# A change to a kernel

A Trainium2 kernel in raw Bass. Each change is traced through the code before it is run; then its result is given, and at the end why.

## The inputs

From the reference program:

~~~python
kernel_name = 'mk_xattn_seq_d2_seqx_r2_c2e7a7'
~~~

The reference program's inputs, by name, type and shape:

~~~text
x: float32 [16, 256, 2048]
ctx_4096: float32 [16, 256, 2048]
mask_Bx1x4096_ff1: float32 [16, 1, 2048]
L0_xattn_Wq: float32 [256, 256]
L0_xattn_bq: float32 [256]
L0_xattn_Wk: float32 [256, 256]
L0_xattn_bk: float32 [256]
L0_xattn_Wv: float32 [256, 256]
L0_xattn_bv: float32 [256]
L0_xattn_Wo: float32 [256, 256]
L0_xattn_bo: float32 [256]
L0_xattn_gn_w: float32 [256]
L0_xattn_gn_b: float32 [256]
L1_xattn_W_in: float32 [768, 256]
L1_xattn_b_in: float32 [768]
L1_xattn_W_out: float32 [256, 256]
L1_xattn_b_out: float32 [256]
~~~

## The kernel

This version passes the check below. Parts that the changes do not touch are left out, as marked.

~~~python
import concourse.bass as bass
from concourse import mybir
from contextlib import ExitStack
F32 = mybir.dt.float32
F32R = mybir.dt.float32r
BF16 = mybir.dt.bfloat16
ALU = mybir.AluOpType
ACT = mybir.ActivationFunctionType
AX = mybir.AxisListType
P = 128
SAMPLES, E, L = 16, 256, 2048
HEADS, CHUNK, DH = 8, 64, 32
HALVES = E // P
BT = 512
BLOCKS = L // BT
PAIRS = BT // P
SLOTS = BLOCKS * PAIRS
HP = HEADS // 2
RING = 4
LAG = 2
EPS = 1e-5
NEG = -1e9
SCALE0 = 1.0 / E ** 0.5
SCALE1 = 1.0 / DH ** 0.5
OFF_HEAD = -3e38
Q_W, K_W, V_W, O_W = range(4)
C_IDENT, C_HEAD, C_RESID, C_MEAN, C_NEG = 0, P, 2 * P, 2 * P + 2 * E, 3 * P + 2 * E
C_ALL = C_NEG + P
V_BQ0, V_BV0, V_BO0, V_GW, V_GB, V_BQ1, V_BK1, V_BV1, V_BO1 = range(9)
S_SPLIT_T, S_GRAM, S_HL, S_HLT, S_SUM, S_T1, S_SC, S_U, S_M, S_X, S_MX = 0, 1, 4, 5, 6, 7, 8, 10, 11, 11, 12
T_X1, T_Z, T_Z_STATS, T_STAT, T_FINAL, T_STORE = 1, 3, 4, 8, 9, 9
def build(nc, x, ctx, ctx_t, mask, w0, w1, cols, bk0, consts, out):
    x_d = x.rearrange("n (h p) t -> n p h t", p=P)
    y_d = ctx.rearrange("n (h p) t -> n p h t", p=P)
    yt_d = ctx_t.rearrange("n (l p) c -> n p l c", p=P)
    mask_rows_d = mask.rearrange("n a (r c k) -> n (a c) r k", c=2, k=CHUNK)
    out_d = out.rearrange("n (h p) t -> n p h t", p=P)
    es = ExitStack()
    with es:
        def sb(name, shape, dt=F32):
            return es.enter_context(nc.sbuf_tensor(name, shape, dt))
        def sem(name):
            return es.enter_context(nc.semaphore(name))
        cst = sb("cst", [P, C_ALL])
        ident, head_mask = cst[:, C_IDENT:C_IDENT + P], cst[:, C_HEAD:C_HEAD + P]
        resid = cst[:, C_RESID:C_RESID + 2 * E].rearrange("p (j o) -> p j o", j=HALVES)
        mean_mat = cst[:, C_MEAN:C_MEAN + P]
        neg_sel = sb("neg_sel", [P, P], BF16)
        w0_sb = sb("w0_sb", [P, 4, HALVES, E])
        w1_hi = sb("w1_hi", [P, 4, HALVES, E], F32R)
        w1_lo = sb("w1_lo", [P, 4, HALVES, E], F32R)
        col = sb("col", [P, 9, HALVES])
        bk_row = sb("bk_row", [P, E])
        bk_l = sb("bk_l", [P, E])
        c1 = sb("c1", [P, HALVES])
        y_raw = sb("y_raw", [P, 2, HALVES, BT])
        yt_raw = sb("yt_raw", [P, 2, PAIRS, E])
        x_raw = sb("x_raw", [P, 2, HALVES, BT])
# ... lines 59 to 61 left out
        y_lo = sb("y_lo", [P, 2, HALVES, BT], F32R)
        yt_hl = sb("yt_hl", [P, PAIRS, 2, E], F32R)
        x_hi = sb("x_hi", [P, HALVES, BT], F32R)
        x_lo = sb("x_lo", [P, HALVES, BT], F32R)
        att_hi = sb("att_hi", [P, 2, HALVES, BT], F32R)
        att_lo = sb("att_lo", [P, 2, HALVES, BT], F32R)
        k_s = sb("k_s", [P, HALVES, 2, PAIRS * CHUNK])
        q_st = sb("q_st", [P, 2, HP, PAIRS, 2, CHUNK])
        k_bd = sb("k_bd", [P, 2, HP, 2, PAIRS * CHUNK])
        v_bd = sb("v_bd", [P, 2, PAIRS, 2, HP, 2, DH])
        blocked = sb("blocked", [P, 2, PAIRS, CHUNK], BF16)
        prob = sb("prob", [P, RING, HEADS, CHUNK])
        prob_t = sb("prob_t", [P, 2, HP, P])
        row_max = sb("row_max", [P, RING, HEADS])
        row_sum = sb("row_sum", [P, RING, HEADS])
        row_inv = sb("row_inv", [P, RING, HEADS])
        y_sums = sb("y_sums", [P, HALVES, BLOCKS])
        y_sum = sb("y_sum", [P, HALVES])
# ... lines 80 to 101 left out
        gn = sb("gn", [P, 2, HALVES])
        z_stats = sb("z_stats", [P, HALVES, BLOCKS, 6])
        z_mv = sb("z_mv", [P, HALVES, 2])
        z_var = sb("z_var", [P, HALVES])
        z_rstd = sb("z_rstd", [P, HALVES])
        z_shift = sb("z_shift", [P, HALVES])
        s_ps = [es.enter_context(nc.psum_tensor(f"s_ps{i}", [P, 512], F32)) for i in range(2)]
        pt_ps = es.enter_context(nc.psum_tensor("pt_ps", [P, HP, P], F32))
        av_ps = es.enter_context(nc.psum_tensor("av_ps", [P, HALVES, P], F32))
        pj_ps = [es.enter_context(nc.psum_tensor(f"pj_ps{i}", [P, 512], F32)) for i in range(2)]
        l0_ps = [es.enter_context(nc.psum_tensor(f"l0_ps{i}", [P, 512], F32)) for i in range(2)]
        weights_in = sem("weights_in")
        zeroed = sem("zeroed")
        consts_done = sem("consts_done")
        w_hi_done = sem("w_hi_done")
        w_lo_done = sem("w_lo_done")
        c1_ready = sem("c1_ready")
        y_in = [sem(f"y_in{i}") for i in range(2)]
        yt_in = [sem(f"yt_in{i}") for i in range(2)]
        x_in = [sem(f"x_in{i}") for i in range(2)]
        mask_b_in = [sem(f"mask_b_in{i}") for i in range(2)]
        mask_r_in = [sem(f"mask_r_in{i}") for i in range(2)]
        k_moved = [sem(f"k_moved{i}") for i in range(2)]
        y_hi_done, y_lo_done = sem("y_hi_done"), sem("y_lo_done")
        yt_hi_done, yt_lo_done = sem("yt_hi_done"), sem("yt_lo_done")
        x_hi_done, x_lo_done = sem("x_hi_done"), sem("x_lo_done")
        blocked_done = sem("blocked_done")
        scores_ready, max_done, shifted = sem("scores_ready"), sem("max_done"), sem("shifted")
        exp_done, sum_done, inv_done = sem("exp_done"), sem("sum_done"), sem("inv_done")
        probs_done, transposed, pt_copied = sem("probs_done"), sem("transposed"), sem("pt_copied")
        av_ready, att_hi_done, att_lo_done = sem("av_ready"), sem("att_hi_done"), sem("att_lo_done")
        qkv_ready, qkv_copied = sem("qkv_ready"), sem("qkv_copied")
# ... lines 134 to 149 left out
        def count(n, per, i, inc=1):
            return n * (per * inc) + (i + 1) * inc
        def exists(n, per, i):
            return not isinstance(n, int) or n * per + i >= 0
        def over_samples(eng, body):
            body(0, True, False)
            with eng.Fori(1, SAMPLES - 1) as n:
                body(n, False, False)
            body(SAMPLES - 1, False, True)
        block = es.enter_context(nc.Block())
        @block.sync
        def _(sp):
            def load_y(n, b):
                if exists(n, 4, b - 2):
                    sp.wait_ge(y_hi_done, count(n, 4, b - 2))
                if exists(n, 4, b - 2):
                    sp.wait_ge(y_lo_done, count(n, 4, b - 2))
                sp.dma_start(y_raw[:, b % 2], y_d[n + b // 4][:, :, (b % 4) * BT:(b % 4 + 1) * BT]).then_inc(y_in[b % 2], 16)
            def load_yt(n, q):
                if exists(n, 4, q - 2):
                    sp.wait_ge(yt_hi_done, count(n, 4, q - 2))
                if exists(n, 4, q - 2):
                    sp.wait_ge(yt_lo_done, count(n, 4, q - 2))
                sp.dma_start(yt_raw[:, q % 2], yt_d[n + q // 4][:, (q % 4) * PAIRS:(q % 4 + 1) * PAIRS, :]).then_inc(yt_in[q % 2], 16)
            def load_x(n, q):
                if exists(n, 4, q - 2):
                    sp.wait_ge(x_hi_done, count(n, 4, q - 2))
                if exists(n, 4, q - 2):
                    sp.wait_ge(x_lo_done, count(n, 4, q - 2))
                sp.dma_start(x_raw[:, q % 2], x_d[n + q // 4][:, :, (q % 4) * BT:(q % 4 + 1) * BT]).then_inc(x_in[q % 2], 16)
            def load_mask_b(n, b):
                if exists(n, 8, 2 * (b - 2) + 1):
                    sp.wait_ge(u_done, count(n, 8, 2 * (b - 2) + 1))
                sp.dma_start(mask_b[:, b % 2], mask[n][:, b * BT:(b + 1) * BT].to_broadcast([P, BT])).then_inc(mask_b_in[b % 2], 16)
            def load_mask_r(n, b):
                if exists(n, 4, b - 2):
                    sp.wait_ge(blocked_done, count(n, 4, b - 2))
                for part in range(3):
                    sp.dma_start(mask_r[2 * part:2 * part + 2, b % 2],
                                 mask_rows_d[n + b // 4][:, (b % 4) * PAIRS:(b % 4 + 1) * PAIRS, :]).then_inc(mask_r_in[b % 2], 16)
            def move_k(n, b):
                sp.wait_ge(qkv_copied, count(n, 24, 6 * b + 3))
                for par in range(2):
                    for h in range(2):
                        for c in range(2):
                            sp.dma_start(k_bd[64 * c + 32 * h:64 * c + 32 * h + 32, b % 2, par::2, h, :],
                                         k_s[64 * par + 32 * h:64 * par + 32 * h + 32, :, c, :]).then_inc(k_moved[b % 2], 16)
            def store(n, q):
                sp.wait_ge(final_done, count(n, 4, q))
                sp.dma_start(out_d[n][:, :, q * BT:(q + 1) * BT], o_sb[:, :, q * BT:(q + 1) * BT]).then_inc(stored, 16)
            load_y(0, 0)
            load_mask_r(0, 0)
            sp.dma_start(cst[:, :], consts).then_inc(weights_in, 16)
            sp.dma_start(col[:, :, :], cols).then_inc(weights_in, 16)
            sp.dma_start(u_sb[:, :, :], w1).then_inc(weights_in, 16)
            load_y(0, 1)
            load_yt(0, 0)
            load_yt(0, 1)
            sp.dma_start(w0_sb[:, :, :, :], w0).then_inc(weights_in, 16)
            sp.dma_start(bk_row[:, :], bk0.to_broadcast([P, E])).then_inc(weights_in, 16)
            load_mask_r(0, 1)
            load_y(0, 2)
            load_x(0, 0)
            load_x(0, 1)
            sp.wait_ge(zeroed, 3)
            move_k(0, 0)
            def body(n, first, last):
                for s in range(SLOTS):
                    b, j = divmod(s, PAIRS)
                    if j == 0:
                        if not (last and b + 3 >= BLOCKS):
                            load_y(n, b + 3)
                        load_mask_b(n, b)
                        if not (last and b + 2 >= BLOCKS):
                            load_mask_r(n, b + 2)
                    for start, load in ((S_SPLIT_T + 1, load_yt), (S_X + 1, load_x)):
                        q = s - start + 2
                        if 2 <= q < 6 and not (last and q >= 4):
                            load(n, q)
                    if j == 1 and not (last and b + 1 >= BLOCKS):
                        move_k(n, b + 1)
                    if not first and T_STORE <= s < T_STORE + 2:
                        for q in (2 * (s - T_STORE), 2 * (s - T_STORE) + 1):
                            store(n - 1, q)
            over_samples(sp, body)
            for q in range(BLOCKS):
                store(SAMPLES - 1, q)
            sp.wait_ge(stored, 16 * BLOCKS * SAMPLES)
        @block.tensor
        def _(pe):
            mm = nc.tensor.matmul
            def three_pass(dst, parts):
                todo = [(lh[a], rh[c]) for lh, rh in parts for a, c in ((0, 0), (0, 1), (1, 0))]
                for i, (lhs, rhs) in enumerate(todo):
                    last = mm(dst, lhs, rhs, start=i == 0, stop=i == len(todo) - 1)
                return last
            def scores(n, s):
                b, j = divmod(s, PAIRS)
                if j == 0:
                    pe.wait_ge(qkv_copied, count(n, 24, 6 * b + 1))
                    pe.wait_ge(k_moved[b % 2], count(n, 2, b // 2, 8 * 16))
                    pe.wait_ge(blocked_done, count(n, 4, b))
                if exists(n, 16, s - 2):
                    pe.wait_ge(shifted, count(n, 16, s - 2))
                dst = s_ps[s % 2]
                mm(dst[:, :].rearrange("p (h k) -> p h k", h=HEADS), neg_sel[:, :],
                   blocked[:, b % 2, j, :].unsqueeze(1).to_broadcast([P, HEADS, CHUNK]), start=True, stop=False)
                for hp in range(HP):
                    last = mm(dst[:, hp * P:(hp + 1) * P].rearrange("p (h k) -> p h k", h=2),
                              q_st[:, b % 2, hp, j, :, :].rearrange("p c q -> p (c q)"),
                              k_bd[:, b % 2, hp, :, j * CHUNK:(j + 1) * CHUNK], start=False, stop=hp == HP - 1)
                last.then_inc(scores_ready, 1)
            def transpose(n, s):
                pe.wait_ge(probs_done, count(n, 16, s))
                if exists(n, 16, s - 1):
                    pe.wait_ge(pt_copied, count(n, 16, s - 1))
                for hp in range(HP):
                    last = nc.tensor.transpose(pt_ps[:, hp, :], prob[:, s % RING, 2 * hp:2 * hp + 2, :].rearrange("p h k -> p (h k)"), ident)
                last.then_inc(transposed, 1)
            def values(n, s):
                b, j = divmod(s, PAIRS)
                pe.wait_ge(qkv_copied, count(n, 24, 6 * b + 5))
                pe.wait_ge(pt_copied, count(n, 16, s))
                if exists(n, 16, s - 1):
                    pe.wait_ge(att_lo_done, count(n, 16, s - 1))
                for hp in (0, 2, 1, 3):
                    for c in range(2):
                        w = v_bd[:, b % 2, j, c, hp, :, :].rearrange("p h d -> p (h d)")
                        last = mm(av_ps[64 * (hp % 2):64 * (hp % 2) + 64, hp // 2, c * CHUNK:(c + 1) * CHUNK], w,
                                  prob_t[:, s % 2, hp, c * CHUNK:(c + 1) * CHUNK], start=True, stop=True)
                last.then_inc(av_ready, 1)
            def wpair(which, i, o0, on):
                return w1_hi[:, which, i, o0:o0 + on], w1_lo[:, which, i, o0:o0 + on]
            def qk(n, b, which, g):
                bank = g
                if which == Q_W and g == 0:
                    pe.wait_ge(y_hi_done, count(n, 4, b))
                    pe.wait_ge(y_lo_done, count(n, 4, b))
                    if exists(n, 24, 6 * (b - 1) + 5):
                        pe.wait_ge(qkv_copied, count(n, 24, 6 * (b - 1) + 5))
                elif which == Q_W:
                    if exists(n, 8, 2 * (b - 3) + 1):
                        pe.wait_ge(u_done, count(n, 8, 2 * (b - 3) + 1))
                else:
                    pe.wait_ge(qkv_copied, count(n, 24, 6 * b + g))
                three_pass(pj_ps[bank][:, :], [(wpair(which, i, g * P, P), (y_hi[:, b % 2, i, :], y_lo[:, b % 2, i, :]))
                                               for i in range(HALVES)]).then_inc(qkv_ready, 1)
            def v(n, b, m):
                pe.wait_ge(qkv_copied, count(n, 24, 6 * b + (2 if m == 0 else 4)))
                for t in range(2):
                    cut = slice((2 * m + t) * P, (2 * m + t + 1) * P)
                    last = three_pass(pj_ps[0][:, t * E:(t + 1) * E],
                                      [((y_hi[:, b % 2, i, cut], y_lo[:, b % 2, i, cut]), wpair(V_W, i, 0, E)) for i in range(HALVES)])
                last.then_inc(qkv_ready, 1)
# ... lines 304 to 374 left out
            def mean_over_partitions(n):
                pe.wait_ge(o_aggr, count(n, 1, 0))
                mm(l0_ps[0][:, 0:1], mean_mat, o_mv[:, 0:1], start=True, stop=True).then_inc(mean_ready, 1)
            def variance_over_partitions(n):
                pe.wait_ge(dev_done, count(n, 1, 0))
                mm(l0_ps[0][:, 1:2], mean_mat, o_dev[:, 1:2], start=True, stop=True).then_inc(var_ready, 1)
            pe.wait_ge(weights_in, 5 * 16)
            w_raw = u_sb[:, :, :].rearrange("p h t -> p (h t)")[:, 0:4 * HALVES * E].rearrange("p (w h o) -> p w h o", w=4, h=HALVES)
# ... lines 383 to 389 left out
            for g in range(2):
                qk(0, 0, Q_W, g)
            for g in range(2):
                qk(0, 0, K_W, g)
            for m in range(2):
                v(0, 0, m)
            pe.wait_ge(zeroed, 3)
            def body(n, first, last):
                for s in range(SLOTS):
                    b, j = divmod(s, PAIRS)
                    scores(n, s)
                    if not (first and s < LAG):
                        transpose(n, s - LAG)
                    if s == 0 and not first:
                        mean_over_partitions(n - 1)
                    if S_GRAM <= s < S_GRAM + BLOCKS:
                        gram_part(n, s - S_GRAM)
                    if S_MX <= s < S_MX + BLOCKS:
                        layer0_output(n, s - S_MX)
                    ahead = not (last and b + 1 >= BLOCKS)
                    if ahead and j < 2:
                        for g in range(2):
                            qk(n, b + 1, (Q_W, K_W)[j], g)
                    elif ahead:
                        v(n, b + 1, j - 2)
                    layer0(n, s)
                    if j >= 2 and not (first and b == 0):
                        wout(n, b - 1, j - 2)
                    if not (first and s < LAG):
                        values(n, s - LAG)
                    if s == 0 and not first:
                        variance_over_partitions(n - 1)
# ... lines 422 to 431 left out
        def _(act):
            copy = nc.scalar.copy
            def split_y(n, b):
                act.wait_ge(y_in[b % 2], count(n, 2, b // 2, 16))
                if exists(n, 24, 6 * (b - 2) + 5):
                    act.wait_ge(qkv_ready, count(n, 24, 6 * (b - 2) + 5))
                if b % 4 == 0:
                    if exists(n, 1, b // 4 - 1):
                        act.wait_ge(y_sum_done, count(n, 1, b // 4 - 1))
                for i in range(HALVES):
                    last = nc.scalar.activation(y_hi[:, b % 2, i, :], y_raw[:, b % 2, i, :], ACT.Copy,
                                                accum_out=y_sums[:, i, b % 4:b % 4 + 1])
                last.then_inc(y_hi_done, 1)
            def split_yt(n, q):
                act.wait_ge(yt_in[q % 2], count(n, 2, q // 2, 16))
                if exists(n, 4, q - 1):
                    act.wait_ge(gram_ready, count(n, 4, q - 1))
                copy(yt_hl[:, :, 0, :], yt_raw[:, q % 2]).then_inc(yt_hi_done, 1)
            def split_x(n, q):
                act.wait_ge(x_in[q % 2], count(n, 2, q // 2, 16))
                if exists(n, 8, 2 * (q - 1) + 1):
                    act.wait_ge(mx_ready, count(n, 8, 2 * (q - 1) + 1))
                copy(x_hi[:, :, :], x_raw[:, q % 2]).then_inc(x_hi_done, 1)
            def copy_q(n, b, g):
                act.wait_ge(qkv_ready, count(n, 24, 6 * b + g))
                if g == 0:
                    if exists(n, 16, 4 * (b - 2) + 3):
                        act.wait_ge(scores_ready, count(n, 16, 4 * (b - 2) + 3))
                for par in range(2):
                    rows = slice(64 * par, 64 * par + 64)
                    for c in range(2):
                        last = nc.scalar.activation(q_st[64 * c:64 * c + 64, b % 2, 2 * g + par, :, c, :],
                                                    pj_ps[g][rows, :].rearrange("p (r c k) -> p r c k", c=2, k=CHUNK)[:, :, c, :],
                                                    ACT.Identity, bias=col[rows, V_BQ1, g:g + 1])
                last.then_inc(qkv_copied, 1)
            def copy_k(n, b, g):
                act.wait_ge(qkv_ready, count(n, 24, 6 * b + 2 + g))
                if g == 0:
                    if exists(n, 2, (b - 1) // 2):
                        act.wait_ge(k_moved[(b - 1) % 2], count(n, 2, (b - 1) // 2, 16 * 8))
                nc.scalar.activation(k_s[:, g, :, :].rearrange("p c (r k) -> p r c k", k=CHUNK),
                                     pj_ps[g][:, :].rearrange("p (r c k) -> p r c k", c=2, k=CHUNK), ACT.Identity,
                                     bias=col[:, V_BK1, g:g + 1]).then_inc(qkv_copied, 1)
            def copy_v(n, b, m):
                act.wait_ge(qkv_ready, count(n, 24, 6 * b + 4 + m))
                if m == 0:
                    if exists(n, 16, 4 * (b - 2) + 3):
                        act.wait_ge(av_ready, count(n, 16, 4 * (b - 2) + 3))
                for c in range(2):
                    src = pj_ps[0][64 * c:64 * c + 64, :].rearrange("p (t q h d) -> p t q h d", t=2, q=HP, h=2)
                    for h in range(2):
                        last = copy(v_bd[64 * h:64 * h + 64, b % 2, 2 * m:2 * m + 2, c, :, h, :], src[:, :, :, h, :])
                last.then_inc(qkv_copied, 1)
            def copy_pt(n, s):
                act.wait_ge(transposed, count(n, 16, s))
                if exists(n, 16, s - 2):
                    act.wait_ge(av_ready, count(n, 16, s - 2))
                copy(prob_t[:, s % 2], pt_ps[:, :, :]).then_inc(pt_copied, 1)
            def exponents(n, s):
                act.wait_ge(shifted, count(n, 16, s))
                nc.scalar.activation(prob[:, s % RING], prob[:, s % RING], ACT.Exp, scale=SCALE1).then_inc(exp_done, 1)
            def group_normed(n, q):
                if q == 0:
                    act.wait_ge(gn_done, count(n, 1, 0))
                act.wait_ge(o_stats_done, count(n, 8, 2 * q + 1))
                for o in range(HALVES):
                    cut = o_sb[:, o, q * BT:(q + 1) * BT]
                    last = nc.scalar.activation(cut, cut, ACT.Identity, scale=gn[:, 0, o:o + 1], bias=gn[:, 1, o:o + 1])
                last.then_inc(x1_done, 1)
            def copy_att(n, s):
                b, j = divmod(s, PAIRS)
                act.wait_ge(av_ready, count(n, 16, s))
                if j == 0:
                    if exists(n, 8, 2 * (b - 2) + 1):
                        act.wait_ge(wout_ready, count(n, 8, 2 * (b - 2) + 1))
                copy(att_hi[:, b % 2, :, j * P:(j + 1) * P], av_ps[:, :, :]).then_inc(att_hi_done, 1)
            def layer0_exponents(n):
                act.wait_ge(a0_shift, count(n, 1, 0))
                for i in range(HALVES):
                    last = nc.scalar.activation(a0[:, i, :], a0[:, i, :], ACT.Exp, bias=a0_max[:, i:i + 1], scale=SCALE0,
                                                accum_out=a0_sum[:, i:i + 1])
                last.then_inc(a0_exp, 1)
            def copy_output(n, q):
                if q == 0:
                    if exists(n - 1, 4, 3):
                        act.wait_ge(stored, count(n - 1, 4, 3, 16))
                for o in range(HALVES):
                    act.wait_ge(mx_ready, count(n, 8, 2 * q + o))
                    nc.scalar.activation(o_sb[:, o, q * BT:(q + 1) * BT], l0_ps[o][:, :], ACT.Identity,
                                         bias=o_bias[:, o:o + 1]).then_inc(o_copied, 1)
            def copy_hl(n):
                act.wait_ge(gram_ready, count(n, 4, 3))
                for i in range(HALVES):
                    last = copy(hl[:, i, :], l0_ps[i][:, E:2 * E])
                last.then_inc(hl_copied, 1)
            def copy_u0(n):
                act.wait_ge(u0_ready, count(n, 1, 0))
                copy(u0[:, :, :], l0_ps[1][:, :].rearrange("p (i o) -> p i o", i=HALVES)).then_inc(u0_copied, 1)
            act.wait_ge(weights_in, 5 * 16)
            w_raw = u_sb[:, :, :].rearrange("p h t -> p (h t)")[:, 0:4 * HALVES * E]
            copy(w1_hi[:, :, :, :].rearrange("p w h o -> p (w h o)"), w_raw).then_inc(w_hi_done, 1)
            nc.scalar.mul(bk_l[:, :], bk_row[:, :], float(L)).then_inc(consts_done, 1)
            split_y(0, 0)
            split_y(0, 1)
            act.wait_ge(zeroed, 3)
            for g in range(2):
                copy_q(0, 0, g)
            for g in range(2):
                copy_k(0, 0, g)
            for m in range(2):
                copy_v(0, 0, m)
            def body(n, first, last):
                for s in range(SLOTS):
                    b, j = divmod(s, PAIRS)
                    if not (first and s < LAG):
                        copy_pt(n, s - LAG)
                    if s == S_HL:
                        copy_hl(n)
                    if s == S_SC + 1:
                        layer0_exponents(n)
                    if S_MX <= s < S_MX + BLOCKS:
                        copy_output(n, s - S_MX)
                    if S_X <= s < S_X + BLOCKS:
                        split_x(n, s - S_X)
                    if S_SPLIT_T <= s < S_SPLIT_T + BLOCKS:
                        split_yt(n, s - S_SPLIT_T)
                    ahead = not (last and b + 1 >= BLOCKS)
                    if ahead and j < 2:
                        for g in range(2):
                            (copy_q, copy_k)[j](n, b + 1, g)
                    elif ahead:
                        copy_v(n, b + 1, j - 2)
                    exponents(n, s)
                    if not (first and s < LAG):
                        copy_att(n, s - LAG)
                    if j == 1 and not (last and b + 2 >= BLOCKS):
                        split_y(n, b + 2)
                    if s == S_U:
                        copy_u0(n)
                    if not first and T_X1 <= s < T_X1 + BLOCKS:
                        group_normed(n - 1, s - T_X1)
# ... lines 573 to 579 left out
        def _(dve):
            tt, stt = nc.vector.tensor_tensor, nc.vector.scalar_tensor_tensor
            def split_y(n, b):
                dve.wait_ge(y_hi_done, count(n, 4, b))
                tt(y_lo[:, b % 2], y_raw[:, b % 2], y_hi[:, b % 2], ALU.subtract).then_inc(y_lo_done, 1)
            def split_yt(n, q):
                dve.wait_ge(yt_hi_done, count(n, 4, q))
                tt(yt_hl[:, :, 1, :], yt_raw[:, q % 2], yt_hl[:, :, 0, :], ALU.subtract).then_inc(yt_lo_done, 1)
            def split_x(n, q):
                dve.wait_ge(x_hi_done, count(n, 4, q))
                tt(x_lo[:, :, :], x_raw[:, q % 2], x_hi[:, :, :], ALU.subtract).then_inc(x_lo_done, 1)
            def flags(n, b):
                dve.wait_ge(mask_r_in[b % 2], count(n, 2, b // 2, 3 * 16))
                if exists(n, 16, 4 * (b - 2) + 3):
                    dve.wait_ge(scores_ready, count(n, 16, 4 * (b - 2) + 3))
                nc.vector.tensor_scalar(blocked[0:6, b % 2], mask_r[:, b % 2], 0.0, None, ALU.is_le).then_inc(blocked_done, 1)
            def shift(n, s):
                dve.wait_ge(scores_ready, count(n, 16, s))
                src = s_ps[s % 2][:, :].rearrange("p (h k) -> p h k", h=HEADS)
                nc.vector.tensor_reduce(row_max[:, s % RING, :], src, AX.X, ALU.max).then_inc(max_done, 1)
                dve.wait_ge(max_done, count(n, 16, s))
                if exists(n, 16, s - RING):
                    dve.wait_ge(transposed, count(n, 16, s - RING))
                tt(prob[:, s % RING], src, row_max[:, s % RING, :].unsqueeze(2).to_broadcast([P, HEADS, CHUNK]),
                   ALU.subtract).then_inc(shifted, 1)
            def sums(n, s):
                dve.wait_ge(exp_done, count(n, 16, s))
                nc.vector.tensor_reduce(row_sum[:, s % RING, :], prob[:, s % RING], AX.X, ALU.add).then_inc(sum_done, 1)
                dve.wait_ge(sum_done, count(n, 16, s))
                if exists(n, 16, s - RING):
                    dve.wait_ge(probs_done, count(n, 16, s - RING))
                nc.vector.reciprocal(row_inv[:, s % RING, :], row_sum[:, s % RING, :]).then_inc(inv_done, 1)
            def att_low(n, s):
                b, j = divmod(s, PAIRS)
                dve.wait_ge(att_hi_done, count(n, 16, s))
                cut = slice(j * P, (j + 1) * P)
                tt(att_lo[:, b % 2, :, cut], av_ps[:, :, :], att_hi[:, b % 2, :, cut], ALU.subtract).then_inc(att_lo_done, 1)
            def branch(n, b, o):
                dve.wait_ge(wout_ready, count(n, 8, 2 * b + o))
                if o == 0:
                    dve.wait_ge(mask_b_in[b % 2], count(n, 2, b // 2, 16))
                stt(out=u_sb[:, o, (b % 4) * BT:(b % 4 + 1) * BT], in0=pj_ps[1][:, :], scalar=c1[:, o:o + 1], in1=mask_b[:, b % 2, :],
                    op0=ALU.add, op1=ALU.mult).then_inc(u_done, 1)
            def layer0(n, s):
                if s == S_HL:
# ... lines 625 to 628 left out
                elif s == S_HLT:
                    dve.wait_ge(hlt_ready, count(n, 1, 0))
                    tt(gram[:, :, :], l0_ps[0][:, :].rearrange("p (i c) -> p i c", i=HALVES), gram[:, :, :], ALU.add).then_inc(gram_done, 1)
                elif s == S_SUM:
                    dve.wait_ge(y_hi_done, count(n, 4, 3))
# ... lines 634 to 668 left out
            def layer0_normalize(n):
                dve.wait_ge(a0_exp, count(n, 1, 0))
                nc.vector.reciprocal(a0_sum[:, :], a0_sum[:, :]).then_inc(a0_step, 1)
                dve.wait_ge(a0_step, count(n, 4, 3))
                tt(a0[:, :, :], a0[:, :, :], a0_sum[:, :].unsqueeze(2).to_broadcast([P, HALVES, P]), ALU.mult).then_inc(a0_done, 1)
            def group_mean(n):
                dve.wait_ge(o_stats_done, count(n, 8, 7))
                nc.vector.tensor_copy(carrier[:, 0:1], ident[:, 0:1])
                nc.vector.bn_aggr(o_mv[:, :], o_stats[:, :, :].rearrange("p a b -> p (a b)")).then_inc(o_aggr, 1)
            def group_deviation(n):
                dve.wait_ge(mean_ready, count(n, 1, 0))
                dve.wait_ge(o_aggr, count(n, 1, 0))
                nc.vector.tensor_copy(o_mu[:, :], l0_ps[0][:, 0:1])
                tt(o_dev[:, 0:1], o_mv[:, 0:1], l0_ps[0][:, 0:1], ALU.subtract).then_inc(dev_step, 1)
                dve.wait_ge(dev_step, count(n, 1, 0))
                stt(out=o_dev[:, 1:2], in0=o_dev[:, 0:1], scalar=o_dev[:, 0:1], in1=o_mv[:, 1:2], op0=ALU.mult, op1=ALU.add).then_inc(dev_done, 1)
            def group_variance(n):
                dve.wait_ge(var_ready, count(n, 1, 0))
                nc.vector.tensor_scalar(o_var[:, :], l0_ps[0][:, 1:2], EPS, None, ALU.add).then_inc(gn_step, 1)
            def stats_of_z(n, q):
                dve.wait_ge(z_done, count(n, 4, q))
                for o in range(HALVES):
                    nc.vector.bn_stats(z_stats[:, o, q, :], o_sb[:, o, q * BT:(q + 1) * BT]).then_inc(z_stats_done, 1)
            def instance_norm(n):
                dve.wait_ge(z_stats_done, count(n, 8, 7))
                nc.vector.tensor_copy(carrier[:, 0:1], ident[:, 0:1])
                for o in range(HALVES):
                    last = nc.vector.bn_aggr(z_mv[:, o, :], z_stats[:, o, :, :].rearrange("p a b -> p (a b)"))
                last.then_inc(z_step, 1)
                dve.wait_ge(z_step, count(n, 1, 0))
                nc.vector.tensor_scalar(z_var[:, :], z_mv[:, :, 1], EPS, None, ALU.add).then_inc(z_norm_step, 1)
            def result(n, q):
                if q == 0:
                    dve.wait_ge(z_norm_done, count(n, 1, 0))
                for o in range(HALVES):
                    cut = o_sb[:, o, q * BT:(q + 1) * BT]
                    last = nc.vector.tensor_scalar(cut, cut, z_rstd[:, o:o + 1], z_shift[:, o:o + 1], ALU.mult, ALU.subtract)
                last.then_inc(final_done, 1)
            nc.vector.memset(blocked[:, :, :, :], 0.0).then_inc(blocked_zero, 1)
            nc.vector.memset(q_st[:, :, :, :, :, :], 0.0).then_inc(zeroed, 1)
            dve.wait_ge(blocked_zero, 1)
            flags(0, 0)
            dve.wait_ge(weights_in, 5 * 16)
            nc.vector.tensor_copy(neg_sel[:, :], cst[:, C_NEG:C_NEG + P])
            dve.wait_ge(c1_ready, 1)
            tt(c1[:, :], l0_ps[0][:, 0:HALVES], col[:, V_BO1, :], ALU.add).then_inc(c1_done, 1)
            dve.wait_ge(w_hi_done, 1)
            w_raw = u_sb[:, :, :].rearrange("p h t -> p (h t)")[:, 0:4 * HALVES * E]
            tt(w1_lo[:, :, :, :].rearrange("p w h o -> p (w h o)"), w_raw, w1_hi[:, :, :, :].rearrange("p w h o -> p (w h o)"),
               ALU.subtract).then_inc(w_lo_done, 1)
            split_y(0, 0)
# ... lines 720 to 722 left out
            def body(n, first, last):
                for s in range(SLOTS):
                    b, j = divmod(s, PAIRS)
                    if not (first and s < LAG + 1):
                        att_low(n, s - LAG - 1)
                    if j == 3 and not (first and b == 0):
                        branch(n, b - 1, 0)
                    if j == 0 and not (first and b < 2):
                        branch(n, b - 2, 1)
                    if not (first and s == 0):
                        sums(n, s - 1)
                    shift(n, s)
                    if s == 0 and not first:
                        group_deviation(n - 1)
                    if S_X <= s < S_X + BLOCKS:
                        split_x(n, s - S_X)
                    if S_SPLIT_T <= s < S_SPLIT_T + BLOCKS:
                        split_yt(n, s - S_SPLIT_T)
                    if j == 0 and not (last and b + 1 >= BLOCKS):
                        flags(n, b + 1)
                    if s == 0 and not first:
                        group_variance(n - 1)
                    if not first and T_Z_STATS <= s < T_Z_STATS + BLOCKS:
                        stats_of_z(n - 1, s - T_Z_STATS)
                    if not first and s == T_STAT:
                        instance_norm(n - 1)
                    if not first and T_FINAL <= s < T_FINAL + 2:
                        for q in (2 * (s - T_FINAL), 2 * (s - T_FINAL) + 1):
                            result(n - 1, q)
                    if s == S_SC + 1:
                        layer0_normalize(n)
                    if j == 1 and not (last and b + 2 >= BLOCKS):
                        split_y(n, b + 2)
                    layer0(n, s)
                group_mean(n)
# ... lines 758 to 771 left out
            for q in range(BLOCKS):
                result(n, q)
        @block.gpsimd
        def _(pool):
            def scale_probs(n, s):
                pool.wait_ge(inv_done, count(n, 16, s))
                nc.gpsimd.tensor_tensor(prob[:, s % RING], prob[:, s % RING], row_inv[:, s % RING, :].unsqueeze(2).to_broadcast([P, HEADS, CHUNK]),
                                        ALU.mult).then_inc(probs_done, 1)
            def group_norm(n):
                pool.wait_ge(gn_step, count(n, 1, 0))
                nc.gpsimd.tensor_tensor(o_rstd[:, :], o_var[:, :], power[:, 0:1], ALU.pow).then_inc(gn_step2, 1)
                pool.wait_ge(gn_step2, count(n, 3, 0))
                nc.gpsimd.tensor_tensor(gn[:, 0, :], col[:, V_GW, :], o_rstd[:, 0:1].to_broadcast([P, HALVES]), ALU.mult).then_inc(gn_step2, 1)
                pool.wait_ge(gn_step2, count(n, 3, 1))
                nc.gpsimd.tensor_tensor(gn[:, 1, :], gn[:, 0, :], o_mu[:, 0:1].to_broadcast([P, HALVES]), ALU.mult).then_inc(gn_step2, 1)
                pool.wait_ge(gn_step2, count(n, 3, 2))
                nc.gpsimd.tensor_tensor(gn[:, 1, :], col[:, V_GB, :], gn[:, 1, :], ALU.subtract).then_inc(gn_done, 1)
            def join(n, q):
                pool.wait_ge(x1_done, count(n, 4, q))
                pool.wait_ge(u_done, count(n, 8, 2 * q + 1))
                cut = slice(q * BT, (q + 1) * BT)
                nc.gpsimd.tensor_tensor(o_sb[:, :, cut], o_sb[:, :, cut], u_sb[:, :, cut], ALU.add).then_inc(z_done, 1)
            def instance_norm(n):
                pool.wait_ge(z_norm_step, count(n, 1, 0))
                nc.gpsimd.tensor_tensor(z_rstd[:, :], z_var[:, :], power[:, :], ALU.pow).then_inc(z_rstd_done, 1)
                pool.wait_ge(z_rstd_done, count(n, 1, 0))
                nc.gpsimd.tensor_tensor(z_shift[:, :], z_mv[:, :, 0], z_rstd[:, :], ALU.mult).then_inc(z_norm_done, 1)
            nc.gpsimd.memset(power[:, :], -0.5).then_inc(power_set, 1)
            nc.gpsimd.memset(v_bd[:, :, :, :, :, :, :], 0.0).then_inc(zeroed, 1)
            nc.gpsimd.memset(k_bd[:, :, :, :, :], 0.0).then_inc(zeroed, 1)
            def body(n, first, last):
                for s in range(SLOTS):
                    if not (first and s == 0):
                        scale_probs(n, s - 1)
                    if s == 0 and not first:
                        group_norm(n - 1)
                    if not first and T_Z <= s < T_Z + BLOCKS:
                        join(n - 1, s - T_Z)
                    if s == T_STAT and not first:
                        instance_norm(n - 1)
            pool.wait_ge(power_set, 1)
            over_samples(pool, body)
            scale_probs(SAMPLES - 1, SLOTS - 1)
            group_norm(SAMPLES - 1)
            for q in range(BLOCKS):
                join(SAMPLES - 1, q)
            instance_norm(SAMPLES - 1)
def kernel(x, ctx_4096, mask_Bx1x4096_ff1, L0_xattn_Wq, L0_xattn_bq, L0_xattn_Wk, L0_xattn_bk, L0_xattn_Wv, L0_xattn_bv,
# ... lines 820 to 824 left out
    def halves(w):
        return np.asarray(w).reshape(HALVES, P, -1).transpose(1, 0, 2)
# ... lines 827 to 829 left out
                   halves(np.asarray(L0_xattn_Wo).T)], axis=1)
    w1 = np.zeros((P, HALVES * L), np.float32)
    w1[:, :4 * HALVES * E] = np.stack([halves(w_in[:E].T), halves(w_in[E:2 * E].T), halves(w_in[2 * E:].T),
                                       halves(np.asarray(L1_xattn_W_out).T)], axis=1).reshape(P, -1)
    cols = np.stack([halves(v)[:, :, 0] for v in (L0_xattn_bq, L0_xattn_bv, L0_xattn_bo, L0_xattn_gn_w, L0_xattn_gn_b,
                                                  b_in[:E], b_in[E:2 * E], b_in[2 * E:], L1_xattn_b_out)], axis=1)
    consts = np.zeros((P, C_ALL), np.float32)
    consts[:, C_IDENT:C_IDENT + P] = np.eye(P)
    consts[:, C_HEAD:C_HEAD + P] = np.where(np.arange(P)[:, None] // DH == np.arange(P)[None, :] // DH, 0.0, OFF_HEAD)
    for j in range(HALVES):
        consts[:, C_RESID + j * E + j * P:C_RESID + j * E + (j + 1) * P] = np.eye(P)
    consts[:, C_MEAN:C_MEAN + P] = 1.0 / P
    rest = np.float32(NEG / SCALE1)
# ... lines 843 to 854 left out
    for name, a in given.items():
        arrays[f"in_{name}"] = np.ascontiguousarray(a)
        args[name] = nc.dram_tensor(f"in_{name}", a.shape, mybir.dt.float32, kind="ExternalInput").ap()
    args["out"] = nc.dram_tensor("out_z", (SAMPLES, E, L), mybir.dt.float32, kind="ExternalOutput").ap()
# ... lines 859 to 861 left out
~~~

## The check

Each version is built for the chip and then run in the instruction-level simulator with its race detector on. The run must end, and the outputs must be finite and agree with the reference within bounds. A version can fail by a data race, a semaphore race, a deadlock, NaN or inf, wrong values, a read of memory that it has not written, or a refusal by the build. The simulator fills memory that was never written with NaN and refuses most reads of bytes that still belong to an earlier tile. The race detector takes semaphore waits and drains, with what follows from them, as order. Queue order serves between TensorE's matmuls and transposes, except in the row-tile case below; on another engine it does not order a compute instruction's write after an earlier compute instruction's read, whatever the distance. It also counts as data races, when nothing orders them, two engines on one PSUM bank and 32-partition quadrant, reads included; two matmuls from different row tiles of one tiling mode into one bank and quadrant; and two Pool instructions in which different Q7 cores both read or both write the same 16 partitions, the cores being counted from each operand's start partition. A wait on an engine's compute instruction covers its earlier compute instructions. Most reads of SBUF or PSUM bytes last written under another tensor's name are refused, padding included.

## Change 1, to the kernel above

~~~diff
--- before.py
+++ after.py
@@ -27,6 +27,9 @@
 C_IDENT, C_HEAD, C_RESID, C_MEAN, C_NEG = 0, P, 2 * P, 2 * P + 2 * E, 3 * P + 2 * E
 C_ALL = C_NEG + P
 V_BQ0, V_BV0, V_BO0, V_GW, V_GB, V_BQ1, V_BK1, V_BV1, V_BO1 = range(9)
+V_BK1_H = (V_BK1, 9)
+V_SEL = 10
+V_ALL = 11
 S_SPLIT_T, S_GRAM, S_HL, S_HLT, S_SUM, S_T1, S_SC, S_U, S_M, S_X, S_MX = 0, 1, 4, 5, 6, 7, 8, 10, 11, 11, 12
 T_X1, T_Z, T_Z_STATS, T_STAT, T_FINAL, T_STORE = 1, 3, 4, 8, 9, 9
 def build(nc, x, ctx, ctx_t, mask, w0, w1, cols, bk0, consts, out):
@@ -49,7 +52,7 @@
         w0_sb = sb("w0_sb", [P, 4, HALVES, E])
         w1_hi = sb("w1_hi", [P, 4, HALVES, E], F32R)
         w1_lo = sb("w1_lo", [P, 4, HALVES, E], F32R)
-        col = sb("col", [P, 9, HALVES])
+        col = sb("col", [P, V_ALL, HALVES])
         bk_row = sb("bk_row", [P, E])
         bk_l = sb("bk_l", [P, E])
         c1 = sb("c1", [P, HALVES])
@@ -65,12 +68,11 @@
         x_lo = sb("x_lo", [P, HALVES, BT], F32R)
         att_hi = sb("att_hi", [P, 2, HALVES, BT], F32R)
         att_lo = sb("att_lo", [P, 2, HALVES, BT], F32R)
-        k_s = sb("k_s", [P, HALVES, 2, PAIRS * CHUNK])
-        q_st = sb("q_st", [P, 2, HP, PAIRS, 2, CHUNK])
-        k_bd = sb("k_bd", [P, 2, HP, 2, PAIRS * CHUNK])
+        q_s = sb("q_s", [P, 2, HALVES, BT])
+        k_bd = sb("k_bd", [P, 2, HALVES, 2, BT])
         v_bd = sb("v_bd", [P, 2, PAIRS, 2, HP, 2, DH])
         blocked = sb("blocked", [P, 2, PAIRS, CHUNK], BF16)
-        prob = sb("prob", [P, RING, HEADS, CHUNK])
+        prob = sb("prob", [P, RING, 2, HALVES, 2, CHUNK])
         prob_t = sb("prob_t", [P, 2, HP, P])
         row_max = sb("row_max", [P, RING, HEADS])
         row_sum = sb("row_sum", [P, RING, HEADS])
@@ -105,7 +107,7 @@
         z_var = sb("z_var", [P, HALVES])
         z_rstd = sb("z_rstd", [P, HALVES])
         z_shift = sb("z_shift", [P, HALVES])
-        s_ps = [es.enter_context(nc.psum_tensor(f"s_ps{i}", [P, 512], F32)) for i in range(2)]
+        s_ps = es.enter_context(nc.psum_tensor("s_ps", [P, 2, 2, HALVES, 2, CHUNK], F32))
         pt_ps = es.enter_context(nc.psum_tensor("pt_ps", [P, HP, P], F32))
         av_ps = es.enter_context(nc.psum_tensor("av_ps", [P, HALVES, P], F32))
         pj_ps = [es.enter_context(nc.psum_tensor(f"pj_ps{i}", [P, 512], F32)) for i in range(2)]
@@ -121,7 +123,6 @@
         x_in = [sem(f"x_in{i}") for i in range(2)]
         mask_b_in = [sem(f"mask_b_in{i}") for i in range(2)]
         mask_r_in = [sem(f"mask_r_in{i}") for i in range(2)]
-        k_moved = [sem(f"k_moved{i}") for i in range(2)]
         y_hi_done, y_lo_done = sem("y_hi_done"), sem("y_lo_done")
         yt_hi_done, yt_lo_done = sem("yt_hi_done"), sem("yt_lo_done")
         x_hi_done, x_lo_done = sem("x_hi_done"), sem("x_lo_done")
@@ -187,13 +188,6 @@
                 for part in range(3):
                     sp.dma_start(mask_r[2 * part:2 * part + 2, b % 2],
                                  mask_rows_d[n + b // 4][:, (b % 4) * PAIRS:(b % 4 + 1) * PAIRS, :]).then_inc(mask_r_in[b % 2], 16)
-            def move_k(n, b):
-                sp.wait_ge(qkv_copied, count(n, 24, 6 * b + 3))
-                for par in range(2):
-                    for h in range(2):
-                        for c in range(2):
-                            sp.dma_start(k_bd[64 * c + 32 * h:64 * c + 32 * h + 32, b % 2, par::2, h, :],
-                                         k_s[64 * par + 32 * h:64 * par + 32 * h + 32, :, c, :]).then_inc(k_moved[b % 2], 16)
             def store(n, q):
                 sp.wait_ge(final_done, count(n, 4, q))
                 sp.dma_start(out_d[n][:, :, q * BT:(q + 1) * BT], o_sb[:, :, q * BT:(q + 1) * BT]).then_inc(stored, 16)
@@ -211,8 +205,6 @@
             load_y(0, 2)
             load_x(0, 0)
             load_x(0, 1)
-            sp.wait_ge(zeroed, 3)
-            move_k(0, 0)
             def body(n, first, last):
                 for s in range(SLOTS):
                     b, j = divmod(s, PAIRS)
@@ -226,8 +218,6 @@
                         q = s - start + 2
                         if 2 <= q < 6 and not (last and q >= 4):
                             load(n, q)
-                    if j == 1 and not (last and b + 1 >= BLOCKS):
-                        move_k(n, b + 1)
                     if not first and T_STORE <= s < T_STORE + 2:
                         for q in (2 * (s - T_STORE), 2 * (s - T_STORE) + 1):
                             store(n - 1, q)
@@ -246,25 +236,26 @@
             def scores(n, s):
                 b, j = divmod(s, PAIRS)
                 if j == 0:
-                    pe.wait_ge(qkv_copied, count(n, 24, 6 * b + 1))
-                    pe.wait_ge(k_moved[b % 2], count(n, 2, b // 2, 8 * 16))
+                    pe.wait_ge(qkv_copied, count(n, 24, 6 * b + 3))
                     pe.wait_ge(blocked_done, count(n, 4, b))
                 if exists(n, 16, s - 2):
                     pe.wait_ge(shifted, count(n, 16, s - 2))
-                dst = s_ps[s % 2]
-                mm(dst[:, :].rearrange("p (h k) -> p h k", h=HEADS), neg_sel[:, :],
-                   blocked[:, b % 2, j, :].unsqueeze(1).to_broadcast([P, HEADS, CHUNK]), start=True, stop=False)
-                for hp in range(HP):
-                    last = mm(dst[:, hp * P:(hp + 1) * P].rearrange("p (h k) -> p h k", h=2),
-                              q_st[:, b % 2, hp, j, :, :].rearrange("p c q -> p (c q)"),
-                              k_bd[:, b % 2, hp, :, j * CHUNK:(j + 1) * CHUNK], start=False, stop=hp == HP - 1)
+                for r in range(2):
+                    mm(s_ps[:, r, s % 2, :, :, :].rearrange("p g h k -> p (g h) k"), neg_sel[:, :],
+                       blocked[:, b % 2, j, :].unsqueeze(1).to_broadcast([P, HP, CHUNK]), start=True, stop=False)
+                for g in range(HALVES):
+                    for r, c in ((0, 0), (1, 1), (0, 1), (1, 0)):
+                        rows = slice(64 * r, 64 * r + 64)
+                        cut = slice((2 * j + c) * CHUNK, (2 * j + c + 1) * CHUNK)
+                        last = mm(s_ps[64 * c:64 * c + 64, r, s % 2, g, :, :], q_s[rows, b % 2, g, cut], k_bd[rows, b % 2, g, :, cut],
+                                  start=False, stop=g == HALVES - 1)
                 last.then_inc(scores_ready, 1)
             def transpose(n, s):
                 pe.wait_ge(probs_done, count(n, 16, s))
                 if exists(n, 16, s - 1):
                     pe.wait_ge(pt_copied, count(n, 16, s - 1))
                 for hp in range(HP):
-                    last = nc.tensor.transpose(pt_ps[:, hp, :], prob[:, s % RING, 2 * hp:2 * hp + 2, :].rearrange("p h k -> p (h k)"), ident)
+                    last = nc.tensor.transpose(pt_ps[:, hp, :], prob[:, s % RING, hp % 2, hp // 2, :, :].rearrange("p h k -> p (h k)"), ident)
                 last.then_inc(transposed, 1)
             def values(n, s):
                 b, j = divmod(s, PAIRS)
@@ -393,7 +384,6 @@
                 qk(0, 0, K_W, g)
             for m in range(2):
                 v(0, 0, m)
-            pe.wait_ge(zeroed, 3)
             def body(n, first, last):
                 for s in range(SLOTS):
                     b, j = divmod(s, PAIRS)
@@ -457,21 +447,13 @@
                 if g == 0:
                     if exists(n, 16, 4 * (b - 2) + 3):
                         act.wait_ge(scores_ready, count(n, 16, 4 * (b - 2) + 3))
-                for par in range(2):
-                    rows = slice(64 * par, 64 * par + 64)
-                    for c in range(2):
-                        last = nc.scalar.activation(q_st[64 * c:64 * c + 64, b % 2, 2 * g + par, :, c, :],
-                                                    pj_ps[g][rows, :].rearrange("p (r c k) -> p r c k", c=2, k=CHUNK)[:, :, c, :],
-                                                    ACT.Identity, bias=col[rows, V_BQ1, g:g + 1])
-                last.then_inc(qkv_copied, 1)
+                nc.scalar.activation(q_s[:, b % 2, g, :], pj_ps[g][:, :], ACT.Identity, bias=col[:, V_BQ1, g:g + 1]).then_inc(qkv_copied, 1)
             def copy_k(n, b, g):
                 act.wait_ge(qkv_ready, count(n, 24, 6 * b + 2 + g))
-                if g == 0:
-                    if exists(n, 2, (b - 1) // 2):
-                        act.wait_ge(k_moved[(b - 1) % 2], count(n, 2, (b - 1) // 2, 16 * 8))
-                nc.scalar.activation(k_s[:, g, :, :].rearrange("p c (r k) -> p r c k", k=CHUNK),
-                                     pj_ps[g][:, :].rearrange("p (r c k) -> p r c k", c=2, k=CHUNK), ACT.Identity,
-                                     bias=col[:, V_BK1, g:g + 1]).then_inc(qkv_copied, 1)
+                for h in range(2):
+                    last = nc.scalar.activation(k_bd[:, b % 2, g, h, :], pj_ps[g][:, :], ACT.Identity, scale=col[:, V_SEL, h:h + 1],
+                                                bias=col[:, V_BK1_H[h], g:g + 1])
+                last.then_inc(qkv_copied, 1)
             def copy_v(n, b, m):
                 act.wait_ge(qkv_ready, count(n, 24, 6 * b + 4 + m))
                 if m == 0:
@@ -489,7 +471,8 @@
                 copy(prob_t[:, s % 2], pt_ps[:, :, :]).then_inc(pt_copied, 1)
             def exponents(n, s):
                 act.wait_ge(shifted, count(n, 16, s))
-                nc.scalar.activation(prob[:, s % RING], prob[:, s % RING], ACT.Exp, scale=SCALE1).then_inc(exp_done, 1)
+                cut = prob[:, s % RING].rearrange("p r g h k -> p (r g h k)")
+                nc.scalar.activation(cut, cut, ACT.Exp, scale=SCALE1).then_inc(exp_done, 1)
             def group_normed(n, q):
                 if q == 0:
                     act.wait_ge(gn_done, count(n, 1, 0))
@@ -533,7 +516,7 @@
             nc.scalar.mul(bk_l[:, :], bk_row[:, :], float(L)).then_inc(consts_done, 1)
             split_y(0, 0)
             split_y(0, 1)
-            act.wait_ge(zeroed, 3)
+            act.wait_ge(zeroed, 1)
             for g in range(2):
                 copy_q(0, 0, g)
             for g in range(2):
@@ -595,16 +578,17 @@
                 nc.vector.tensor_scalar(blocked[0:6, b % 2], mask_r[:, b % 2], 0.0, None, ALU.is_le).then_inc(blocked_done, 1)
             def shift(n, s):
                 dve.wait_ge(scores_ready, count(n, 16, s))
-                src = s_ps[s % 2][:, :].rearrange("p (h k) -> p h k", h=HEADS)
-                nc.vector.tensor_reduce(row_max[:, s % RING, :], src, AX.X, ALU.max).then_inc(max_done, 1)
+                src = s_ps[:, :, s % 2, :, :, :].rearrange("p r g h k -> p r (g h) k")
+                top = row_max[:, s % RING, :].rearrange("p (r q) -> p r q", r=2)
+                nc.vector.tensor_reduce(top, src, AX.X, ALU.max).then_inc(max_done, 1)
                 dve.wait_ge(max_done, count(n, 16, s))
                 if exists(n, 16, s - RING):
                     dve.wait_ge(transposed, count(n, 16, s - RING))
-                tt(prob[:, s % RING], src, row_max[:, s % RING, :].unsqueeze(2).to_broadcast([P, HEADS, CHUNK]),
+                tt(prob[:, s % RING].rearrange("p r g h k -> p r (g h) k"), src, top.unsqueeze(3).to_broadcast([P, 2, HP, CHUNK]),
                    ALU.subtract).then_inc(shifted, 1)
             def sums(n, s):
                 dve.wait_ge(exp_done, count(n, 16, s))
-                nc.vector.tensor_reduce(row_sum[:, s % RING, :], prob[:, s % RING], AX.X, ALU.add).then_inc(sum_done, 1)
+                nc.vector.tensor_reduce(row_sum[:, s % RING, :], prob[:, s % RING].rearrange("p r g h k -> p (r g h) k"), AX.X, ALU.add).then_inc(sum_done, 1)
                 dve.wait_ge(sum_done, count(n, 16, s))
                 if exists(n, 16, s - RING):
                     dve.wait_ge(probs_done, count(n, 16, s - RING))
@@ -705,7 +689,6 @@
                     last = nc.vector.tensor_scalar(cut, cut, z_rstd[:, o:o + 1], z_shift[:, o:o + 1], ALU.mult, ALU.subtract)
                 last.then_inc(final_done, 1)
             nc.vector.memset(blocked[:, :, :, :], 0.0).then_inc(blocked_zero, 1)
-            nc.vector.memset(q_st[:, :, :, :, :, :], 0.0).then_inc(zeroed, 1)
             dve.wait_ge(blocked_zero, 1)
             flags(0, 0)
             dve.wait_ge(weights_in, 5 * 16)
@@ -775,7 +758,8 @@
         def _(pool):
             def scale_probs(n, s):
                 pool.wait_ge(inv_done, count(n, 16, s))
-                nc.gpsimd.tensor_tensor(prob[:, s % RING], prob[:, s % RING], row_inv[:, s % RING, :].unsqueeze(2).to_broadcast([P, HEADS, CHUNK]),
+                cut = prob[:, s % RING].rearrange("p r g h k -> p (r g h) k")
+                nc.gpsimd.tensor_tensor(cut, cut, row_inv[:, s % RING, :].unsqueeze(2).to_broadcast([P, HEADS, CHUNK]),
                                         ALU.mult).then_inc(probs_done, 1)
             def group_norm(n):
                 pool.wait_ge(gn_step, count(n, 1, 0))
@@ -798,7 +782,6 @@
                 nc.gpsimd.tensor_tensor(z_shift[:, :], z_mv[:, :, 0], z_rstd[:, :], ALU.mult).then_inc(z_norm_done, 1)
             nc.gpsimd.memset(power[:, :], -0.5).then_inc(power_set, 1)
             nc.gpsimd.memset(v_bd[:, :, :, :, :, :, :], 0.0).then_inc(zeroed, 1)
-            nc.gpsimd.memset(k_bd[:, :, :, :, :], 0.0).then_inc(zeroed, 1)
             def body(n, first, last):
                 for s in range(SLOTS):
                     if not (first and s == 0):
@@ -833,6 +816,13 @@
                                        halves(np.asarray(L1_xattn_W_out).T)], axis=1).reshape(P, -1)
     cols = np.stack([halves(v)[:, :, 0] for v in (L0_xattn_bq, L0_xattn_bv, L0_xattn_bo, L0_xattn_gn_w, L0_xattn_gn_b,
                                                   b_in[:E], b_in[E:2 * E], b_in[2 * E:], L1_xattn_b_out)], axis=1)
+    pick = np.arange(P) // DH % 2
+    cols = np.concatenate([cols, np.zeros((P, 2, HALVES), np.float32)], axis=1)
+    cols[pick == 0, V_BK1_H[1]] = 0.0
+    cols[pick == 1, V_BK1_H[1]] = cols[pick == 1, V_BK1_H[0]]
+    cols[pick == 1, V_BK1_H[0]] = 0.0
+    for h in range(2):
+        cols[pick == h, V_SEL, h] = 1.0
     consts = np.zeros((P, C_ALL), np.float32)
     consts[:, C_IDENT:C_IDENT + P] = np.eye(P)
     consts[:, C_HEAD:C_HEAD + P] = np.where(np.arange(P)[:, None] // DH == np.arange(P)[None, :] // DH, 0.0, OFF_HEAD)
~~~

### Trace

**1. The diff, hunk by hunk.**
- Constants: `V_BK1_H = (6, 9)`, `V_SEL = 10`, `V_ALL = 11`. `col` grows from 9 to 11 entries of HALVES.
- `k_s` and `q_st` go. `q_s` [P, 2, 2, 512] arrives. `k_bd` becomes [P, 2, 2, 2, 512], and `prob` becomes [P, 4, r=2, g=2, h=2, 64].
- `s_ps`: two one-bank tensors become one tensor [P, r=2, s%2=2, g=2, h=2, 64].
- `k_moved`, `move_k` and its calls go, with SP's `zeroed` wait.
- `scores`: waits on `qkv_copied` index 6b+3, then two mask matmuls and eight 64-row matmuls.
- `transpose`: reads `prob` by (hp%2, hp//2). PE's `zeroed` wait goes.
- `copy_q`: one activation. `copy_k`: two activations with pointer scale and bias.
- `exponents`, `shift`, `sums`, `scale_probs`: new views. The ACT wait on `zeroed` becomes 1.
- The memsets of `q_st` and `k_bd` go.
- Host `cols` gains two columns.

**2. Host columns and the first read of `col`.** `cols` is [128, 9, 2], concatenated to [128, 11, 2], and the DMA fills all of `col[:, :, :]`. `pick` is 0 for partitions 0–31 and 64–95, and 1 otherwise. Column 9 takes the K bias where pick is 1, column 6 keeps it where pick is 0, and column 10 holds the selectors. ACT waits `weights_in` for 80 before `copy_k`. With h=0, a pick-0 row gets 1·k+bias and a pick-1 row gets 0·k+0. The block structure of `k_bd` is therefore written in full, and the deleted memset is not needed.

**3. Do the removed semaphores leave a wait unmet?** `zeroed` is now incremented once, by the `v_bd` memset, and the printed ACT wait asks for 1. SP and PE no longer wait on it. PE's `values` reads `v_bd` only after `qkv_copied`, which follows that ACT wait. No printed user of `k_moved` remains. The `qkv_copied` count is six per block: two Q, two K, two V. For b=0, `scores` needs index 3, value 4, which is the second K copy. PE issues the qk matmuls before the loop, so no cycle appears.

**4. Reuse of `q_s` and `k_bd`.** At b=2, `copy_q` g=0 waits `scores_ready` for index 3, which is the last reader of slot 0 by block 0. `copy_k(n, 2, ...)` comes later on ACT behind that same wait, and overwrites `k_bd` slot 0 with all its readers finished. On a sample turn, b=4 waits for index 11, the last slot of block 2, which also used slot 0. This closes.

**5. Head mapping.** Channel row 64r+32h+d in half g is head 4g+2r+h. Its pair is hp=2g+r. `transpose` reads `prob[..., hp % 2, hp // 2, ...]`, which is r, g. The contraction over 64 rows with `k_bd` zero outside head h leaves only that head. For c, the output partitions are 64c..64c+63 and the chunk is 2j+c for queries and keys, as `values` expects. `row_max` viewed as (r, q=(g h)) matches `src`, and `sums` and `scale_probs` flatten in the same order. The values agree.

**6. PSUM geometry of `s_ps`.** Strides in fp32 are: h 64, g 128, s%2 256, r 512. So r selects a whole 2 KiB bank, and s%2 selects a half of 256 columns inside it. The total remains two banks. Each matmul stays in one bank.

Is there a clash of row tiles? Rows 0–63 write only bank 0 and rows 64–127 only bank 1. The two tiles with r=0 differ in c, so they lie in different quadrants. The mask matmul uses the full array. No two row tiles of one mode share a bank.

Do the bits hold? The mask matmul with `start=True` clears the bank's bits, then sets its own 256 columns on all quadrants. The following `start=False` matmuls accumulate there. The other half belongs to slot s-1, whose group has ended on PE. The Trainium skill's PSUM page says only bits are cleared, not data, so the finished half survives.

**7. Who reads the other half meanwhile?** Before the change, slots 0 and 1 lay in separate banks. Now both banks hold both slots. DVE `shift(n, s)` reads `s_ps[:, :, s % 2, ...]`, both banks and all 128 partitions, twice: in the `tensor_reduce` and in the subtract. PE's `scores(n, s)` waits only

`if exists(n, 16, s - 2): pe.wait_ge(shifted, count(n, 16, s - 2))`

First trips: `scores(0, 0)` raises `scores_ready` to 1, and DVE starts `shift(0, 0)` on banks 0 and 1. `scores(0, 1)` has s-2 = -1, so `exists` is false; j=1 adds no wait. Its mask matmuls write columns 256–511 of both banks. At s=2 the wait is `shifted` >= 1, which covers shift 0 but not shift 1.

**8. Does another PE wait between them imply `shifted` for s-1?** During PE iteration 0 of the first sample: `transpose` and `values` are skipped because s < LAG. `qk(0, 1, Q_W, 0)` waits `y_hi_done` and `y_lo_done` for 2, and `qkv_copied` for 6. The ACT copies behind 6 precede the loop. `y_lo_done` 2 belongs to `split_y(0, 1)`; DVE's in-loop `split_y` calls begin with block 2 at s=1, so its place is before the loop, in partly omitted lines. `qk(..., 1)` waits on `u_done` only if index 2·(1-3)+1 = -3 exists, which it does not. `layer0(0, 0)` is left out, so it is not relied on.

A middle trip without that doubt is s=6 to s=7 of a general sample. In iteration 6 `transpose(4)` waits `probs_done` for slot 4. `v(n, 2, 0)` waits for K copies that ACT makes in iteration 5, after `exponents(4)`, hence at most `shifted` for 4. `values(4)` waits `att_lo_done` for slot 3, which DVE issues before `shift(6)`. Nothing printed reaches `shifted` for 6. `layer0` and `wout` are partly unseen, but `wout` handles the previous block, whose attention work predates `shift(6)`.

**9. Is that overlap counted?** The PSUM page says that different engines on one bank and quadrant collide even at disjoint columns, and its rule is to guard by bank × quadrant. Here PE writes bank 0, partitions 0–127, while DVE reads the same bank and quadrants. The separate column halves give no protection. The check counts precisely this pair as a data race.

**10. Remaining operands.** The four-dimensional DVE views keep one PSUM input in the subtract; `top` is SBUF. The pointer scale and bias on ACT are [P, 1] and legal. The Pool in-place multiply uses matching partitions. No refusal is seen.

**11. Weighing.** Addressing, counts, buffer reuse and values hold. The fault is the merged score banks: a wait two slots back was enough for alternating banks, but not for alternating halves of the same two banks. The pair is met in the first slots and recurs through the samples. Unseen layer0 waits could hide individual slots but hardly all. The forecast is a PSUM bank data race between PE `scores(s+1)` and DVE `shift(s)`.

Verdict before the run: it fails with a data race (chance of passing: 5 in 100).

### Result

The version failed with a data race.

~~~text
PsumBankConflict: PSUM bank conflict (core 0): PE WRITE(s_ps) and the earlier DVE READ(s_ps) both use PSUM bank 0, partitions 0-31, and nothing orders them: the earlier instruction is DVE instruction #8 and engine PE is only synchronized with DVE instructions through #7.
Prior Instruction I-4179 : DVE TensorReduce wait:S[scores_ready]>=1 out=[dt.float32@row_max_set:[[32, 128], [1, 8]]] in=[dt.float32@s_ps_set:[[1024, 128], [512, 2], [64, 4], [1, 64]]] op=AluOpType.max axis=AxisListType.X  update:S[max_done]++1
Current Instruction I-452 :  PE Matmult out=[dt.float32@s_ps_set+256:[[1024, 128], [1, 256]]] in=[dt.bfloat16@blocked_set+64:[[512, 128], [0, 4], [1, 64]], dt.bfloat16@neg_sel_set:[[128, 128], [1, 128]]] start_tensor_calc=True stop_tensor_calc=False tile_size=(128, 128) tile_position=(0, 0) 
~~~

## Trying a fix

Step 7 found this fault: the mask `Matmult` at `s_ps_set+256` meets DVE instruction #8, the `TensorReduce` of slot 0, in bank 0, while PE is ordered only through #7. `scores(n, s)` has to wait for `shifted` of s-1.

~~~diff
--- before.py
+++ after.py
@@ -239,6 +239,6 @@
                     pe.wait_ge(qkv_copied, count(n, 24, 6 * b + 3))
                     pe.wait_ge(blocked_done, count(n, 4, b))
-                if exists(n, 16, s - 2):
-                    pe.wait_ge(shifted, count(n, 16, s - 2))
+                if exists(n, 16, s - 1):
+                    pe.wait_ge(shifted, count(n, 16, s - 1))
                 for r in range(2):
                     mm(s_ps[:, r, s % 2, :, :, :].rearrange("p g h k -> p (g h) k"), neg_sel[:, :],
~~~

The wait for `shifted` of s-1 puts both DVE reads of the shared banks before the next mask matmul. The new risk is a deadlock. `values` in the preceding PE trip already waits for `att_low` at the start of DVE trip s-1; between that and `shift(n, s - 1)`, the printed waits need only earlier PE trips. Row tiles remain in separate banks. A second fault hidden by the early stop is the larger doubt. Chance of passing: 88 in 100.

The patched version passed the check.

The pass confirms that the patched wait closes the fault and deadlocks nowhere in the simulator; the patched version was not run on a chip. It is a cure: it moves only the wait. Given up is the overlap of `scores(n, s)` with `shift(n, s - 1)`, so the two `s % 2` halves no longer serve as a double buffer.

## Why change 1 failed

A PSUM reuse wait has to follow the bank and quadrant, not the columns: the Trainium skill's PSUM page gives that rule. Before the change `s_ps[s % 2]` put neighbouring slots in different banks, which made the s-2 wait enough.

The kernel could go wrong on a chip too: that page reports overlapping PE writes and VectorE reads there as a hardware error in which the reader mostly gets wrong data.

The trace in hindsight. The forecast before change 1 was right. Steps 6 and 7 decided it, and they hold: the strides put both slots in both banks, and the s-2 guard is absent at s = 1.

Step 8 rested partly on left-out lines: the pre-loop place of `split_y(0, 1)` on DVE, and the bodies of `layer0` and `wout`. The failing run settles the doubt for the first slots, since nothing hidden orders PE behind that read. It stopped there, so the middle trip, s = 6 to s = 7, was not tested with the old wait. The patched version passed with the wait moved to s-1.

To carry over. When alternating PSUM buffers are re-laid so that alternate slots become column halves of shared banks, recheck every reuse wait by bank and quadrant: a wait two slots back must become one slot back, unless another wait already orders the neighbouring slot's reads.
